# A change to a kernel

A Trainium2 kernel in raw Bass. Each change is traced through the code before it is run; then its result is given, and at the end why.

## The inputs

From the reference program:

~~~python
kernel_name = 'mk_gps_d1_gnn_r8_e88e23'
~~~

The reference program's inputs, by name, type and shape:

~~~text
x: float32 [6250, 256]
src: int32 [100000]
dst: int32 [100000]
L0_gnn_W1: float32 [256, 256]
L0_gnn_att_src1: float32 [4, 64]
L0_gnn_att_dst1: float32 [4, 64]
L0_gnn_b1: float32 [256]
L0_gnn_W2: float32 [256, 256]
L0_gnn_att_src2: float32 [4, 64]
L0_gnn_att_dst2: float32 [4, 64]
L0_gnn_b2: float32 [256]
L0_mix_Wqkv: float32 [1536, 256]
L0_mix_Wout: float32 [256, 512]
L0_mix_bout: float32 [256]
L0_ffn_gate_w: float32 [256, 16]
L0_ffn_gate_b: float32 [16]
L0_ffn_w1: float32 [16, 256, 512]
L0_ffn_b1: float32 [16, 512]
L0_ffn_w2: float32 [16, 512, 256]
L0_ffn_b2: float32 [16, 256]
L0_ffn_gamma: float32 [256]
L0_ffn_beta: float32 [256]
~~~

## The kernel

This version passes the check below. Parts that the changes do not touch are left out, as marked.

~~~python
from contextlib import ExitStack
import numpy as np
import concourse.bass as bass
from concourse import mybir
F32 = mybir.dt.float32
BF16 = mybir.dt.bfloat16
I32 = mybir.dt.int32
I16 = mybir.dt.int16
U32 = mybir.dt.uint32
ALU = mybir.AluOpType
ACT = mybir.ActivationFunctionType
AX = mybir.AxisListType
ds = bass.ds
P = 128
N = 6250
E = 100000
C = 256
H = 4
# ... lines 19 to 21 left out
KT = 8
CE = KT * P
SLOTS = 3
# ... lines 25 to 37 left out
NX = 16
FF = 512
A2 = 2 * N
XT = (A2 + NX * (P - 1)) // P
assert (E - FULL * CE) % KT == 0 and REST < P
def hold(eng, sem, value, tick):
    eng.wait_ge(sem, value)
    eng.sem_inc(tick, 1)
class Chain:
# ... lines 47 to 52 left out
    def hold(self, ins, tick):
        self.n += 1
        ins.then_inc(self.sem, 1)
        hold(self.eng, self.sem, self.base + self.n, tick)
# ... lines 57 to 60 left out
def skewed(eng, n, period, head, tail, stages):
# ... lines 62 to 65 left out
        for o, step in stages:
# ... lines 67 to 70 left out
    if turns:
        with eng.Fori(0, turns) as m:
            for r in range(period):
                for o, step in stages:
                    k = start + r - o
                    step(m * period + k, k % period, m + k // period)
# ... lines 77 to 79 left out
def tiles(eng, *stages):
    def told(step):
        return lambda i, q, u: step(i, q)
    skewed(eng, NT, BUFS, BUFS, 1, [(o, told(step)) for o, step in stages])
# ... lines 84 to 87 left out
def build(nc, a, out):
# ... lines 89 to 92 left out
    srcp = scratch("srcp", (NC * CE,), I32)
    codes_d = scratch("codes_d", (NC * CE,), I16)
    xnT_d = scratch("xnT_d", (NT, P, C))
    table = [scratch("table0", (NT * P, GW)), scratch("table1", (NT * P, GW))]
    xf_d = scratch("xf_d", ((NT + 1) * P, GW))
# ... lines 98 to 104 stand in the diff
        def stage(program, *args):
            own = []
            def sem(name):
                own.append(nc.alloc_semaphore(name=name))
                return own[-1]
            program(nc, *args, sem)
            nc.clear_and_free_semaphores(own)
            nc.all_engine_barrier()
        ident = sb("ident", [P, P])
# ... lines 114 to 118 left out
        landed = sb("landed", [1, 2, XT], I32)
# ... lines 120 to 122 left out
        acc = sb("acc", [P, NT + 3, GW])
        extra = acc[:, NT, 0:4 * (NT + 1)].rearrange("p (t c) -> p t c", c=4)
        with ExitStack() as gnn:
            identb = sb("identb", [P, P], BF16, gnn)
            iota = sb("iota", [P, P], BF16, gnn)
            mixM = sb("mixM", [P, 2, C], F32, gnn)
# ... lines 129 to 134 left out
            attention = (xnT_d, eps, wkvT, wq, woutT, zmix, sq, ks, vs, xnT, dotsT, mixM)
# ... lines 136 to 145 left out
            own = sb("own", [P, NT + 2, H], F32, gnn)
# ... lines 147 to 153 left out
            ahead = w1[:, 12:16].rearrange("p e k f -> p (e k f)")
            hidden = (a, table[1], ident, dtab, wext1, spare, w1[:, 7].rearrange("p k f -> p (k f)"))
# ... lines 156 to 161 left out
            with ExitStack() as edge:
                idx = sb("idx", [P, SLOTS, KT], I32, edge)
# ... lines 164 to 176 left out
    nc.clear_and_free_semaphores([weights_in, *firsts[0], *firsts[1]])
def prepare(nc, a, srcp, codes_d, partition, ident, identb, ones, iota, eps, code, lower, upper, first_tile, passes,
            acc, dtab, dotsT, wext, attention_weights, sem):
    with ExitStack() as ctx:
        def sb(name, shape, dt=F32):
            return ctx.enter_context(nc.sbuf_tensor(name, shape, dt))
# ... lines 183 to 215 left out
        psW = ctx.enter_context(nc.psum_tensor("pe_psW", [P, 512], F32))
# ... lines 217 to 354 left out
def project_inputs(nc, a, xnT_d, table, ident, eps, acc, dtab, wext, sem):
    with ExitStack() as ctx:
        def sb(name, shape, dt=F32):
            return ctx.enter_context(nc.sbuf_tensor(name, shape, dt))
        def pb(name, shape):
            return ctx.enter_context(nc.psum_tensor(name, shape, F32))
# ... lines 361 to 403 left out
        def _(act):
            def project(i, q):
# ... lines 406 to 423 left out
        def _(pe):
            def project(i, q):
# ... lines 426 to 450 left out
def bounds(nc, layer, ident, ones, acc, dtab, own, peak, parts, wide, srcp, table, idx, G, ahead, sem):
    with ExitStack() as ctx:
        def sb(name, shape, dt=F32):
            return ctx.enter_context(nc.sbuf_tensor(f"{name}_{layer}", shape, dt))
# ... lines 455 to 465 left out
        @block.sync
        def _(sp):
            sp.dma_start(idx[:, 0, :], srcp[0:CE].rearrange("(p t) -> p t", t=KT)).then_inc(ahead[0], 16)
        @block.gpsimd
        def _(pool):
# ... lines 471 to 477 stand in the diff
            full = acc[:, 0:NT - 1, C:GW].rearrange("p i h -> p h i")
            chain.link(dve.tensor_reduce(low[:], full, AX.X, ALU.min))
            chain.link(dve.tensor_reduce(ends[:, 0:H], full, AX.X, ALU.max))
            chain.link(dve.tensor_tensor(low[0:LAST, :], low[0:LAST, :], acc[0:LAST, NT - 1, C:GW], ALU.min))
            chain.link(dve.tensor_tensor(ends[0:LAST, 0:H], ends[0:LAST, 0:H], acc[0:LAST, NT - 1, C:GW], ALU.max))
            dve.tensor_scalar(ends[:, H:2 * H], low[:], -1.0, None, ALU.mult).then_inc(s["ends"], 1)
            dve.wait_ge(s["turned"], 1)
            chain.link(dve.tensor_reduce(head[:], ps[0:2 * H, 0:P], AX.X, ALU.max))
            dve.tensor_scalar(diag[:], ident[0:2 * H, 0:2 * H], head[:, 0:1], None, ALU.mult).then_inc(s["diagonal"], 1)
            chain.link(dve.tensor_tensor(own[:], acc[:, 0:NT + 2, C:GW], dtab[:, 0:NT + 2, :], ALU.add))
            dve.scalar_tensor_tensor(own[:], own[:], SLOPE, own[:], ALU.mult, ALU.max)
# ... lines 489 to 492 left out
            chain.link(dve.tensor_reduce(most[:], spread[:], AX.X, ALU.max))
            chain.link(dve.tensor_scalar(most[:], most[:], FAR, None, ALU.is_gt))
            dve.tensor_copy(wide[:], most[0:1, :])
            chain.link(dve.tensor_tensor(peak[:], dtab[:, 0:NT + 2, :], ends_all[:, 0:H].rearrange("p (o h) -> p o h", o=1).to_broadcast([P, NT + 2, H]), ALU.add))
# ... lines 497 to 507 left out
def maxima(nc, layer, srcp, table, ident, identb, iota, own, peak, parts, wide, windows, sem):
    with ExitStack() as ctx:
        def sb(name, shape, dt=F32):
            return ctx.enter_context(nc.sbuf_tensor(f"{name}_{layer}", shape, dt))
        def pb(name, shape, dt=F32):
            return ctx.enter_context(nc.psum_tensor(f"{name}_{layer}", shape, dt))
        code, code_r, lower, upper, first_tile, window_tile, passes = windows
        idx = sb("mx_idx", [P, KT], I32)
        dwin = sb("mx_dwin", [P, 6 * H], BF16)
# ... lines 517 to 521 left out
        hotT = sb("mx_hotT", [P, KT, P], BF16)
# ... lines 523 to 531 left out
        psD = pb("mx_psD", [P, 2 * KT, 3, H])
        psV = pb("mx_psV", [P, H, P])
        s = {n: sem(f"m{layer}_{n}") for n in ("idx_in", "dwin", "g_in", "pass", "hot", "turned", "hotT", "targets", "placed", "placedT",
                                               "read", "steps", "ends", "tick")}
        block = ctx.enter_context(nc.Block())
        def passes_over(eng, begin, step, end=None):
            rounds = eng.value_load(passes[0:1, 0:1], min_val=1, max_val=NT + 1)
# ... lines 539 to 547 left out
        def _(sp):
            def step(g, c):
                sp.wait_ge(s["read"], g + 1)
                sp.dma_start(idx[:], srcp[ds(c * CE, CE)].rearrange("(p t) -> p t", t=KT)).then_inc(s["idx_in"], 16)
# ... lines 552 to 554 left out
        def _(pool):
            def step(g, c):
                hold(pool, s["idx_in"], g * 16 + 16, s["tick"])
                for k in range(KT):
                    pool.indirect_dma_start(out=G[:, k, :], out_offset=None, in_=table,
                                            in_offset=bass.IndirectOffsetOnAxis(ap=idx[:, k:k + 1], axis=0)).then_inc(s["g_in"], 16)
# ... lines 561 to 563 left out
        def _(dve):
            chain = Chain(dve, s["steps"])
            STEPS = 10
            def step(g, c):
                chain.at(g * STEPS)
                tile = dve.value_load(window_tile[0:1, ds(c, 1)], min_val=0, max_val=NT)
                for k in range(KT):
                    dve.tensor_scalar(hot[:, k, :], iota[:], code_r[:, ds(c * KT + k, 1)], None, ALU.is_equal).then_inc(s["hot"], 1)
                blend(dve, chain, dwin[:], half[:], parts, tile, lower[:, ds(c, 1)], upper[:, ds(c, 1)]).then_inc(s["dwin"], 1)
                dve.wait_ge(s["hot"], g * KT + KT)
                chain.link(dve.tensor_scalar(away[:], hot[:], BIG, -BIG, ALU.mult, ALU.add))
                dve.wait_ge(s["targets"], g + 1)
                chain.link(dve.tensor_reduce(target[:], psD[:].rearrange("p (k g) c h -> p k g h c", g=2)[:, :, 0, :, :], AX.X, ALU.add))
                dve.wait_ge(s["g_in"], g * 16 * KT + 16 * KT)
                ins = dve.tensor_tensor(z[:], target[:], G[:, :, C:GW], ALU.add)
                chain.link(ins)
                dve.sem_inc(s["read"], 1)
                chain.link(dve.scalar_tensor_tensor(z[:], z[:], SLOPE, z[:], ALU.mult, ALU.max))
                for k in range(KT):
                    for h in range(H):
                        dve.scalar_tensor_tensor(placed[:, h, :], hot[:, k, :], z[:, k, h:h + 1], away[:, k, :], ALU.mult, ALU.add).then_inc(s["placed"], 1)
                    dve.wait_ge(s["placedT"], g * KT + k + 1)
                    ins = dve.tensor_reduce(found[:, k, :], psV[:], AX.X, ALU.max)
                    if k == KT - 1:
                        chain.link(ins)
                    else:
                        ins.then_inc(s["tick"], 1)
                chain.link(dve.tensor_reduce(best[:], found[:].rearrange("p k h -> p h k"), AX.X, ALU.max))
                chain.link(dve.tensor_scalar(mine[:, 0, :], best[:], lower[:, ds(c, 1)], far_lo[:, ds(c, 1)], ALU.mult, ALU.add))
                chain.link(dve.tensor_scalar(mine[:, 1, :], best[:], upper[:, ds(c, 1)], far_hi[:, ds(c, 1)], ALU.mult, ALU.add))
                chain.link(dve.tensor_tensor(peak[:, ds(tile, 2), :], peak[:, ds(tile, 2), :], mine[:], ALU.max))
                assert chain.n == STEPS
            def end(r):
# ... lines 597 to 599 left out
            with far(dve):
                dve.tensor_copy(code_r[:], code[:]).then_inc(s["pass"], 1)
                dve.tensor_copy(window_tile[:], first_tile[:]).then_inc(s["pass"], 1)
                dve.tensor_copy(peak[:], own[:]).then_inc(s["pass"], 1)
# ... lines 604 to 611 left out
        def _(act):
            def step(g, c):
                act.wait_ge(s["turned"], g + 1)
                act.activation(hotT[:], psT[:], ACT.Copy).then_inc(s["hotT"], 1)
# ... lines 616 to 618 left out
        def _(pe):
            def step(g, c):
                pe.wait_ge(s["hot"], g * KT + KT)
                for k in range(KT):
                    ins = pe.transpose(psT[:, k, :], hot[:, k, :], identb[:])
                ins.then_inc(s["turned"], 1)
                pe.wait_ge(s["hotT"], g + 1)
                pe.wait_ge(s["dwin"], g + 1)
                for k in range(KT):
                    ins = pe.matmul(psD[:, 2 * k:2 * k + 2, :, :].rearrange("p g c h -> p (g c h)"), hotT[:, k, :], dwin[:], start=True, stop=True)
                ins.then_inc(s["targets"], 1)
                for k in range(KT):
                    pe.wait_ge(s["placed"], (g * KT + k) * H + H)
                    for h in range(H):
                        ins = pe.transpose(psV[:, h, :], placed[:, h, :], ident[:])
                    ins.then_inc(s["placedT"], 1)
            with far(pe):
                passes_over(pe, lambda r: None, step)
def gat_edges(nc, layer, srcp, table, idx, G, ahead, codes_d, partition, iota, acc, own, peak, parts, windows, attention, last, sem):
    with ExitStack() as ctx:
        def sb(name, shape, dt=F32):
            return ctx.enter_context(nc.sbuf_tensor(f"{name}_{layer}", shape, dt))
        def pb(name, shape, dt=F32):
            return ctx.enter_context(nc.psum_tensor(f"{name}_{layer}", shape, dt))
        code, code_r, lower, upper, first_tile, window_tile, passes = windows
        dwin = sb("dwin", [P, SLOTS, 6 * H], BF16)
        half = sb("half", [P, SLOTS, 6 * H], BF16)
        scaled = sb("scaled", [P, 2, KT, GW])
        mark = sb("mark", [P, 1])
        hotf = sb("hotf", [P, SLOTS, KT, P])
        hotT = sb("hotT", [P, 2, KT, P], BF16)
        both = sb("both_e", [P, 2 * KT, H])
# ... lines 651 to 655 left out
        rden = sb("rden", [P, H])
        psA = pb("psA_e", [P, SLOTS, 512])
        if attention:
            xnT_d, eps, wkvT, wq, woutT, zmix, sq, ks, vs, xnT, dotsT, mixM = attention
            a, table_out, ident, dtab, wext, scratch, code_space = last
            ss = sb("ss", [P, 3, 2 * MH])
            rkv = sb("rkv", [P, MH])
            psDW = pb("psDW_e", [P, 512])
            psD, psW = psDW[:, 0:6 * KT * H].rearrange("p (k c h) -> p k c h", c=3, h=H), psDW[:, 256:256 + KT * H]
            psKV = pb("psKV", [P, 2, MI])
            psM = pb("psM", [P, 512])
            psF = pb("psF", [P, 512])
            hidden, hidT = scratch[:, 0:C], scratch[:, C:2 * C].rearrange("p (k f) -> p k f", k=2)
            bias = scratch[:, 2 * C:2 * C + 2]
# ... lines 670 to 676 stand in the diff
            psG = pb("psG", [P, 512])
            taken = [0]
            def part(n):
                taken[0] += n
                return scratch[:, taken[0] - n:taken[0]]
            early = w1e[:].rearrange("p a k f -> p (a k f)")
            x = [early[:, b * C:(b + 1) * C] for b in range(SLOTS)]
            xnT = [early[:, (SLOTS + b) * C:(SLOTS + b + 1) * C] for b in range(SLOTS)]
            codes = part(CE).bitcast(I16).rearrange("p (k f) -> p k f", k=2)
            hidden, xf, xfT, beta, gate = part(C), part(C), part(C), part(C), part(2 * NX).rearrange("p (k e) -> p k e", k=2)
# ... lines 687 to 689 left out
            st, mv, rs = part(6), part(2), part(3)
            masked = hotf[:].rearrange("p q k f -> p (q k f)")[:, 0:NT * NX].rearrange("p (t e) -> p t e", e=NX)
            number_i = sb("number_i", [P, NX], I32)
            number = sb("number", [P, NX])
            top = sb("top", [P, NT, 2])
# ... lines 695 to 703 stand in the diff
        else:
# ... lines 705 to 711 stand in the diff
        PER_STORE = 16 if attention else 32
        def chunks(eng, begin, end, *stages):
            rounds = eng.value_load(passes[0:1, 0:1], min_val=1, max_val=NT + 1)
            with eng.Fori(0, rounds) as r:
                def told(step):
                    return lambda c, k, u: step(r * NC + c, c, k % SLOTS, k % 2, r * len(range(k % SLOTS, NC, SLOTS)) + u * 2 + k // SLOTS)
                def tile_of(step):
                    def even(c, k, u):
                        if k % 2 == 0:
                            b = k // 2
                            step(r * NT + (u * SLOTS + b), u * SLOTS + b, b, r * len(range(b, NT, SLOTS)) + u)
                    return even
                begin(r)
                skewed(eng, NC, 2 * SLOTS, 2, 2, [(o, tile_of(step) if by_tile else told(step)) for o, step, *by_tile in stages])
                end(r)
            return rounds
        def nothing(r):
            pass
        def new_pass(eng):
            return lambda r: hold(eng, s["pass"], r * 3 + 3, s["tick"])
        def new_dest(eng):
            return lambda r: hold(eng, s["dests"], r + 1, s["tick"])
# ... lines 734 to 741 left out
        def _(sp):
            def next_load(r):
                hold(sp, s["logits"], r * NC + NC + SLOTS, s["tick"])
                sp.dma_start(idx[:, 0, :], srcp[0:CE].rearrange("(p t) -> p t", t=KT)).then_inc(s["idx_in0"], 16)
            def load(g, c, q, par, use):
# ... lines 747 to 749 left out
                sp.dma_start(idx[:, q, :], srcp[ds(c * CE, CE)].rearrange("(p t) -> p t", t=KT)).then_inc(s[f"idx_in{q}"], 16)
            def load_codes(g, c, q, par, use):
                hold(sp, s["hotT"], g + 1, s["tick"])
                sp.dma_start(codes[:, par, :], codes_d[ds(c * CE, CE)].rearrange("(o e) -> o e", o=1).to_broadcast([P, CE])).then_inc(s[f"codes_in{par}"], 16)
            sp.sem_inc(s["stored"], PER_STORE)
            if attention:
                for kc in range(2):
                    sp.dma_start(bias[:, kc:kc + 1], a["L0_gnn_b1"][kc * P:(kc + 1) * P].rearrange("(p o) -> p o", o=1)).then_inc(s["constants"], 16)
# ... lines 758 to 761 left out
                rounds = chunks(sp, new_pass(sp), next_load, (0, load), (-1, load_codes), (1, load_x, True))
            else:
                sp.dma_start(bias[0:1, 0:C], a["L0_gnn_b2"].rearrange("(o c) -> o c", o=1)).then_inc(s["constants"], 16)
                sp.dma_start(bias[0:1, C:2 * C], a["L0_mix_bout"].rearrange("(o c) -> o c", o=1)).then_inc(s["constants"], 16)
                sp.dma_start(beta, a["L0_ffn_beta"].rearrange("(o c) -> o c", o=1).to_broadcast([P, C])).then_inc(s["constants"], 16)
                sp.dma_start(gate, a["L0_ffn_gate_w"].rearrange("(k p) e -> p k e", p=P)).then_inc(s["constants"], 16)
                for rows in (xf_d, moe_d):
                    sp.dma_start(rows[NT * P:(NT + 1) * P, 0:C], mixM[:, 0, :]).then_inc(s["constants"], 16)
                sp.dma_start(gbias, a["L0_ffn_gate_b"].rearrange("(o e) -> o e", o=1).to_broadcast([P, NX])).then_inc(s["constants"], 16)
# ... lines 771 to 775 left out
                rounds = chunks(sp, new_pass(sp), next_load, (0, load), (-1, load_codes), (6, load_x, True))
            hold(sp, s["stored"], rounds * (PER_STORE * NT) + PER_STORE, s["tick"])
        @block.gpsimd
        def _(pool):
            steps = Chain(pool, s["dest_steps"])
            def dests():
                pool.tensor_scalar(dest[:], iota[0:1, 0:NT], behind[:, 0:1], float(NT + 2), ALU.add, ALU.min).then_inc(s["dests"], 1)
# ... lines 783 to 789 stand in the diff
                pool.wait_ge(s[f"idx_in{q}"], 16 * use + 16)
                hold(pool, s["scaled"], g + 1, s["tick"])
                gather_rows(q)
            def next_dests(r):
                hold(pool, s["idx_in0"], r * (16 * FIRST) + 16 * FIRST + 16, s["tick"])
                hold(pool, s["scaled"], r * NC + NC + SLOTS, s["tick"])
                gather_rows(0)
                hold(pool, s["stored"], r * (PER_STORE * NT) + PER_STORE * (NT + 1), s["tick"])
                pool.tensor_scalar(behind[:], behind[:], -SPREAD, None, ALU.add).then_inc(s["dest_steps"], 1)
                hold(pool, s["dest_steps"], r + 2, s["tick"])
                dests()
            if not attention:
                pool.iota(number_i[:], pattern=[[1, NX]], base=0, channel_multiplier=0).then_inc(s["number"], 1)
# ... lines 803 to 810 stand in the diff
            dve.sem_inc(s["scaled"], SLOTS)
# ... lines 812 to 817 stand in the diff
            dve.tensor_tensor(own[:], own[:], peak[:], ALU.subtract).then_inc(s["own"], 1)
            dve.wait_ge(s["own_weights"], 1)
            for h in range(H):
# ... lines 821 to 826 stand in the diff
            logit = Chain(dve, s["logit_steps"])
            target, maximum = (both[:].rearrange("p (k g) h -> p k g h", g=2)[:, :, g, :] for g in range(2))
            def one_hot(g, c, q, par, use):
                dve.wait_ge(s[f"codes_in{par}"], g * 8 - par * 8 + 16)
                dve.tensor_scalar(hotT[:, par, :, :].rearrange("p k f -> p (k f)"), codes[:, par, :], mark[:, 0:1], None, ALU.is_equal).then_inc(s["hotT"], 1)
                tile = dve.value_load(window_tile[0:1, ds(c, 1)], min_val=0, max_val=NT)
                chain.at(g * STEPS)
                blend(dve, chain, dwin[:, q, :], half[:, q, :], parts, tile, lower[:, ds(c, 1)], upper[:, ds(c, 1)]).then_inc(s["dwin"], 1)
# ... lines 835 to 850 stand in the diff
                f = G[:, q, :, 0:C].rearrange("p k (h c) -> p k h c", h=H)
                w = psW[:, 0:KT * H].rearrange("p (k h c) -> p k h c", k=KT, c=1).to_broadcast([P, KT, H, CH])
                dve.tensor_tensor(scaled[:, par, :, 0:C].rearrange("p k (h c) -> p k h c", h=H), f, w, ALU.mult).then_inc(s["scaled"], 1)
            def gain(g, c, q, par, use):
                first = dve.value_load(window_tile[0:1, ds(c, 1)], min_val=0, max_val=NT)
                dve.wait_ge(s["added"], g + 1 + SLOTS)
                for half_of, mask in enumerate((lower, upper)):
                    dve.wait_ge(s["acc"], g * 2 + 2 * SLOTS)
                    into = acc[:, ds(first + half_of, 1), :].rearrange("p o f -> p (o f)")
                    dve.scalar_tensor_tensor(into, psA[:, q, 0:GW], mask[:, ds(c, 1)], into, ALU.mult, ALU.add).then_inc(s["acc"], 1)
            def denominators(t, i, b, use):
                dve.wait_ge(s["hidden"], t + 1)
                if attention:
                    dve.wait_ge(s["out"], t * 2 + 2)
                hold(dve, s["acc"], t * 4 + (4 if isinstance(i, int) and i == NT - 1 else 6) + 2 * SLOTS, s["tick"])
                d = dest_of(dve, i)
                dve.reciprocal(rden[:], acc[:, ds(d, 1), C:GW].rearrange("p o h -> p (o h)")).then_inc(s["rden"], 1)
            def next_pass(r):
                dve.wait_ge(s["acc"], r * (2 * NC) + 2 * NC + 2 * SLOTS)
                dve.tensor_scalar(code_r[:], code_r[:], -SPREAD, None, ALU.add).then_inc(s["pass"], 1)
                dve.tensor_scalar(mark[:], mark[:], float(P), None, ALU.add).then_inc(s["pass"], 1)
                nears.at(r * 3 + 1)
                nears.link(dve.tensor_scalar(window_tile[:], window_tile[:], 1.0, closing[:, 0:1], ALU.add, ALU.max))
# ... lines 874 to 876 left out
            if attention:
                def sums(t, i, b, use):
                    dve.wait_ge(s["squared"], t + 1)
                    dve.tensor_reduce(ss[:, 0, :], sq.rearrange("p a (g d) -> p (a g) d", d=MD), AX.X, ALU.add).then_inc(s["kvsum"], 1)
                def keys(t, i, b, use):
# ... lines 882 to 885 left out
                    dve.wait_ge(s["dots"], t + SLOTS)
                    dve.tensor_tensor(ks.rearrange("p (g d) -> p g d", d=MD), psKV[:, 0, :].rearrange("p (g d) -> p g d", d=MD),
                                      rkv[:].rearrange("p (g d) -> p g d", d=1).to_broadcast([P, MH, MD]), ALU.mult).then_inc(s["ks"], 1)
# ... lines 889 to 891 left out
                rounds = chunks(dve, both_new(dve), next_pass, (1, edge_logits), (1, placed), (1, edge_scale), (6, keys, True), (-1, one_hot), (3, gain), (5, denominators, True), (5, sums, True))
                hold(dve, s["dots"], rounds * NT + SLOTS, s["tick"])
                for hp in range(4):
                    for h in range(2):
                        dve.tensor_scalar(dotsT[h * MD:(h + 1) * MD, hp, h * MD:(h + 1) * MD], psM[h * MD:(h + 1) * MD, hp * P + h * MD:hp * P + (h + 1) * MD],
                                          1.0 / N, None, ALU.mult).then_inc(s["end"], 1)
                dve.wait_ge(s["end"], 9)
                dve.tensor_copy(zmix.rearrange("p k f -> p (k f)"), psKV[:].rearrange("p a f -> p (a f)")).then_inc(s["end"], 1)
                dve.wait_ge(s["end"], 11)
                dve.tensor_copy(mixM[:].rearrange("p k f -> p (k f)"), psM[:, 0:2 * C])
            else:
# ... lines 903 to 919 left out
                dve.wait_ge(s["constants"], 112)
                dve.tensor_tensor(bias[0:1, 0:C], bias[0:1, 0:C], bias[0:1, C:2 * C], ALU.add).then_inc(s["bias"], 1)
                dve.memset(acc[:, NT + 2, :], 4.0).then_inc(s["yb"], 1)
                rounds = chunks(dve, both_new(dve), next_pass, (1, edge_logits), (1, placed), (8, scales, True), (1, edge_scale), (-1, one_hot), (3, gain), (5, denominators, True), (7, stats, True), (7, with_beta, True))
# ... lines 924 to 946 left out
        def _(act):
            act.sem_inc(s["hidden"], 1)
            act.wait_ge(s["own"], 1)
            act.activation(acc[:, 0:NT, C:GW], own[:, 0:NT, :], ACT.Exp).then_inc(s["own_weights"], 1)
            def exps(g, c, q, par, use):
                act.wait_ge(s["logits"], g + 1 + SLOTS)
                act.wait_ge(s["added"], g + SLOTS - 1)
                act.activation(scaled[:, par, :, C:GW], t[:], ACT.Exp).then_inc(s["weights"], 1)
                act.activation(psW[:, 0:KT * H].rearrange("p (k h) -> p k h", h=H), t[:], ACT.Exp).then_inc(s["weights"], 1)
            def divide(t, i, b, use):
                d = dest_of(act, i)
                act.wait_ge(s["rden"], t + 1)
                if not attention:
                    act.wait_ge(s["yb"], t + 1)
                act.wait_ge(s["fin_turned" if attention else "mixed"], t + (1 if attention else SLOTS))
                for h in range(H):
                    ins = act.activation(hidden[:, h * CH:(h + 1) * CH], acc[:, ds(d, 1), h * CH:(h + 1) * CH].rearrange("p o f -> p (o f)"), ACT.Copy, scale=rden[:, h:h + 1])
                ins.then_inc(s["hidden"], 1)
            if attention:
                def squares(t, i, b, use):
                    act.wait_ge(s["keys_ps"], t + 1 + SLOTS)
                    act.wait_ge(s["values_ps"], t + 1 + SLOTS)
                    act.wait_ge(s["kvsum"], t + 1)
                    act.activation(sq, psKV[:], ACT.Square).then_inc(s["squared"], 1)
                    act.wait_ge(s["dots"], t + 1)
# ... lines 972 to 975 left out
                def relu(t, i, b, use):
                    act.wait_ge(s["fin_turned"], t + 2)
# ... lines 978 to 981 left out
                def copies(t, i, b, use):
# ... lines 983 to 985 left out
                    act.wait_ge(s["hidden"], t + (2 if isinstance(i, int) and i == NT - 1 else 3))
# ... lines 987 to 994 left out
                act.wait_ge(s["constants"], 32)
                chunks(act, new_dest(act), nothing, (9, store, True), (6, roots, True), (1, exps), (6, divide, True), (5, squares, True), (7, relu, True), (8, copies, True))
            else:
                act.wait_ge(s["codes_in1"], 16)
                act.wait_ge(s["idx_in2"], 16)
# ... lines 1000 to 1004 left out
                def normalise(t, i, b, use):
                    act.wait_ge(s["scale"], t + 1)
                    act.wait_ge(s["fin_turned"], t + 1)
                    act.wait_ge(s["stored"], t * 32 + 32)
                    act.activation(xf, psY[:, 0:C], ACT.Identity, bias=rs[:, 2:3], scale=rs[:, 1:2]).then_inc(s["xf"], 1)
                def xf_turned(t, i, b, use):
                    act.wait_ge(s["fin_turned"], t + 2)
                    act.wait_ge(s["gated"], t + 1)
                    act.activation(xfT, psX[:, 0:2 * P], ACT.Copy).then_inc(s["xfT"], 1)
                def gates(t, i, b, use):
# ... lines 1015 to 1023 left out
                chunks(act, new_dest(act), nothing, (9, store, True), (8, root, True), (1, exps), (13, gates, True), (11, xf_turned, True), (6, divide, True), (8, normalise, True))
# ... lines 1025 to 1027 left out
        def _(pe):
            pe.sem_inc(s["added"], SLOTS)
            pe.sem_inc(s["fin_turned"], 1)
            def targets(g, c, q, par, use):
                pe.wait_ge(s["dwin"], g + 1)
                pe.wait_ge(s["hotT"], g + 3)
                pe.wait_ge(s["target_read"], g + 1)
                if attention and later(c, 1):
                    pe.wait_ge(s["scaled"], g + SLOTS)
# ... lines 1037 to 1059 stand in the diff
                pe.wait_ge(s["scaled"], g + 1 + SLOTS)
                pe.wait_ge(s["acc"], g * 2 + 2)
                for k in range(KT):
                    ins = pe.matmul(psA[:, q, 0:GW], hotf[:, q, k, :], scaled[:, par, k, :], start=(k == 0), stop=(k == KT - 1))
                ins.then_inc(s["added"], 1)
            if attention:
# ... lines 1066 to 1076 left out
                def dots(t, i, b, use):
# ... lines 1078 to 1083 left out
                    ins.then_inc(s["dots"], 1)
                def fin_turn(t, i, b, use):
                    pe.wait_ge(s["hidden"], t + 2)
                    pe.wait_ge(s["out"], t * 2 + 4)
                    for kc in range(2):
                        ins = pe.transpose(psF[:, kc * P:(kc + 1) * P], hidden[:, kc * P:(kc + 1) * P], ident[:])
                    ins.then_inc(s["fin_turned"], 1)
                def project(t, i, b, use):
                    pe.wait_ge(s["relu"], t + 1)
                    for kc in range(2):
                        ins = pe.matmul(psF[:, 0:HW], hidT[:, kc, :], wext[:, kc, :], start=(kc == 0), stop=(kc == 1))
                    ins.then_inc(s["projected"], 1)
                pe.sem_inc(s["dots"], SLOTS)
# ... lines 1097 to 1103 stand in the diff
                    ins = pe.matmul(psKV[:, hp // 2, (hp % 2) * C:(hp % 2 + 1) * C], dotsT[:, hp, :], woutT[:, hp, :], start=True, stop=True)
                ins.then_inc(s["end"], 1)
                pe.wait_ge(s["end"], 10)
                for kc in range(2):
                    for hp in range(4):
                        ins = pe.matmul(psM[:, kc * C:(kc + 1) * C], wq[:, hp, kc * P:(kc + 1) * P], zmix[:, hp, :], start=(hp == 0), stop=(hp == 3))
                ins.then_inc(s["end"], 1)
            else:
                def mix(t, i, b, use):
                    pe.wait_ge(s[f"x_in{b}"], 32 * use + 32)
                    pe.wait_ge(s["hidden"], t + 2)
                    pe.wait_ge(s["xf"], t + 1)
                    for kc in range(2):
                        pe.matmul(psY[:, 0:C], xnT[b][:, kc * P:(kc + 1) * P], mixM[:, kc, :], start=(kc == 0), stop=False)
                    pe.matmul(psY[:, 0:C], ident[:], x[b], start=False, stop=False)
                    pe.matmul(psY[:, 0:C], ones[0:1, :], bias[0:1, 0:C], start=False, stop=False)
                    pe.matmul(psY[:, 0:C], ident[:], hidden, start=False, stop=True).then_inc(s["mixed"], 1)
                def fin_turn(t, i, b, use):
# ... lines 1122 to 1125 left out
                    ins.then_inc(s["fin_turned"], 1)
                def gates(t, i, b, use):
                    pe.wait_ge(s["xfT"], t + 2)
                    pe.wait_ge(s["gate_logits"], t + 1)
                    for kc in range(2):
                        ins = pe.matmul(psG[:, 0:NX], xfT[:, kc * P:(kc + 1) * P], gate[:, kc, :], start=(kc == 0), stop=(kc == 1))
                    ins.then_inc(s["gated"], 1)
                pe.sem_inc(s["mixed"], SLOTS)
# ... lines 1134 to 1141 stand in the diff
            return ctx.enter_context(nc.sbuf_tensor(name, shape, dt))
        GROUP = 3
        groups = [range(g, min(g + GROUP, NT)) for g in range(0, NT, GROUP)]
        rest = w1e[:].rearrange("p a k f -> p (a k f)")[:, NT * 2 * NX:]
        b1, across, before, number = rest[0:NX * FF // P, 0:P], rest[:, P:2 * P], rest[:, 2 * P:3 * P], rest[:, 3 * P:3 * P + NT]
        work = sb("order_work", [P, 4 * NT * NX])
        size = NT * NX
        rank, both = (work[:, o:o + size].rearrange("p (t e) -> p t e", e=NX) for o in (0, 3 * size))
        total, carry = (work[:, o:o + size].rearrange("p (e t) -> p e t", t=NT) for o in (size, 2 * size))
        picked = both
# ... lines 1152 to 1159 left out
        columns = sb("xcolumns", [NX, 2])
        before_i = sb("xbefore_i", [1, XT], I32)
        earlier, idle = acc[0:1, NT + 1, 0:XT], acc[0:1, NT + 1, XT:2 * XT]
# ... lines 1163 to 1176 left out
        s = {n: sem("o_" + n) for n in ("consts", "steps", "both", "ranked", "pads", "slots", "places", "tokens", "listed", "b1", "b1T", "extra",
# ... lines 1178 to 1199 left out
        def _(pool):
            pool.memset(before, 1.0).then_inc(s["pads"], 1)
            pool.iota(across_i[:], pattern=[[1, P]], base=0, channel_multiplier=0).then_inc(s["consts"], 1)
            pool.iota(number_i[:], pattern=[[P, NT]], base=1, channel_multiplier=1).then_inc(s["consts"], 1)
# ... lines 1204 to 1207 left out
        def _(dve):
# ... lines 1209 to 1213 left out
            end = hot[:, NT - 1, :, :].rearrange("p s e -> p (s e)")
            chain.link(dve.tensor_scalar(end, end, before[:, LAST:LAST + 1], None, ALU.mult))
            chain.link(dve.tensor_tensor(both, hot[:, :, 0, :], hot[:, :, 1, :], ALU.add))
            dve.sem_inc(s["both"], 1)
# ... lines 1218 to 1246 left out
            for g, group in enumerate(groups):
# ... lines 1248 to 1250 left out
                for into, width, at, told in ((places, XT, tile, "places"), (slots, P, slot, "slots")):
                    dve.tensor_tensor(into[:, g % 2, 0:n, :], across[:, 0:width].rearrange("p (m f) -> p m f", m=1).to_broadcast([P, n, width]),
                                      at[:, lo:hi, :].rearrange("p t (k f) -> p (t k) f", f=1).to_broadcast([P, n, width]), ALU.is_equal).then_inc(s[told], 1)
                if g == 2:
                    dve.wait_ge(s["column"], 1)
                    chain.link(dve.tensor_copy(columns[:], psE[0:NX, 0:P + 1:P]))
                    dve.tensor_scalar(past[:], across[0:NX, 0:XT], columns[:, 0:1], None, ALU.is_ge).then_inc(s["past"], 1)
# ... lines 1258 to 1298 left out
def experts(nc, a, xf_d, moe_d, spare_d, ident, expert, expert_f, token, landed, w1, w1e, w2, b1T, acc, weights_in, sem):
    with ExitStack() as ctx:
        def sb(name, shape, dt=F32):
            return ctx.enter_context(nc.sbuf_tensor(name, shape, dt))
        def pb(name):
            return ctx.enter_context(nc.psum_tensor(name, [P, 2, 512], F32))
# ... lines 1305 to 1411 left out
        def _(pool):
            def gather(j, q):
                hold(pool, s["source"], j + 1, s["tick"])
                pool.indirect_dma_start(out=x[:, q, :], out_offset=None, in_=xf_d,
                                        in_offset=bass.IndirectOffsetOnAxis(ap=source[:, q:q + 1], axis=0)).then_inc(s[f"x{q}"], 16)
# ... lines 1417 to 1429 left out
def finish(nc, a, moe_d, out, eps, ident, acc, sem):
    with ExitStack() as ctx:
        def sb(name, shape, dt=F32):
            return ctx.enter_context(nc.sbuf_tensor(name, shape, dt))
# ... lines 1434 to 1534 left out
~~~

## The check

Each version is built for the chip and then run in the instruction-level simulator with its race detector on. The run must end, and the outputs must be finite and agree with the reference within bounds. A version can fail by a data race, a semaphore race, a deadlock, NaN or inf, wrong values, a read of memory that it has not written, or a refusal by the build. The simulator fills memory that was never written with NaN and refuses most reads of bytes that still belong to an earlier tile.

## Change 1, to the kernel above

~~~diff
--- before.py
+++ after.py
@@ -98,7 +98,7 @@
     moe_d = scratch("moe_d", ((NT + 1) * P, C))
     spare_d = scratch("spare_d", (2, P, P))
     weights_in = nc.alloc_semaphore(name="weights_in")
-    firsts = [(nc.alloc_semaphore(name=f"ahead{l}_idx_in0"), nc.alloc_semaphore(name=f"ahead{l}_g_half0"), nc.alloc_semaphore(name=f"ahead{l}_g_in0")) for l in range(2)]
+    firsts = [(nc.alloc_semaphore(name=f"ahead{l}_idx_in0"), nc.alloc_semaphore(name=f"ahead{l}_g_in0")) for l in range(2)]
     with ExitStack() as top:
         def sb(name, shape, dt=F32, ctx=top):
             return ctx.enter_context(nc.sbuf_tensor(name, shape, dt))
@@ -471,7 +471,7 @@
             pool.wait_ge(ahead[0], 16)
             for k in range(KT):
                 pool.indirect_dma_start(out=G[:, 0, k, :], out_offset=None, in_=table,
-                                        in_offset=bass.IndirectOffsetOnAxis(ap=idx[:, 0, k:k + 1], axis=0)).then_inc(ahead[1 + 2 * k // KT], 16)
+                                        in_offset=bass.IndirectOffsetOnAxis(ap=idx[:, 0, k:k + 1], axis=0)).then_inc(ahead[1], 16)
         @block.vector
         def _(dve):
             chain = Chain(dve, s["steps"])
@@ -670,7 +670,8 @@
             codes = code_space.bitcast(I16).rearrange("p (k f) -> p k f", k=2)
         else:
             a, xnT_d, xf_d, moe_d, ident, ones, eps, mixM, pair_hot, extra, w1, w1e, weights_in, scratch = last
-            psD = pb("psD_e", [P, 2 * KT, 3, H])
+            psD_bank = pb("psD_e", [P, 512])
+            psD = psD_bank[:, 0:6 * KT * H].rearrange("p (k c h) -> p k c h", c=3, h=H)
             psW = pb("psW_e", [P, KT * H])
             psY = pb("psY", [P, 512])
             psX = pb("psX2", [P, 512])
@@ -695,9 +696,9 @@
             which = sb("which", [P, NT, 2])
             gap = sb("gap", [P, NT])
             one = sb("one", [P, NT])
-        names = ["idx_in1", "idx_in2", "g_half1", "g_half2", "g_in1", "g_in2", "codes_in0", "codes_in1", "hotT", "hotf", "targets", "dwin", "own", "own_weights",
+        names = ["idx_in1", "idx_in2", "g_in1", "g_in2", "codes_in0", "codes_in1", "hotT", "hotf", "targets", "dwin", "own", "own_weights",
                  "own_terms", "target_read", "logits", "weights", "scaled", "added", "acc", "pass", "dests", "dest_steps", "vsteps", "logit_steps", "tick",
-                 "nears", "constants", "rden", "hidden", "fin_turned", "end"]
+                 "nears", "columns", "constants", "rden", "hidden", "fin_turned", "end"]
         if attention:
             names += ["xn_in0", "xn_in1", "xn_in2", "keys_ps", "values_ps", "squared", "kvsum", "kvroot", "ks", "vs", "dots", "key",
                       "relu", "projected", "out", "stored"]
@@ -705,7 +706,7 @@
             names += ["x_in0", "x_in1", "x_in2", "mixed", "halves", "moments", "yb", "root", "inverse", "scale", "xf", "stored", "xfT", "gated",
                       "gate_logits", "number", "gap", "exp", "bias"]
         s = {n: sem(f"g{layer}_{n}") for n in names}
-        s["idx_in0"], s["g_half0"], s["g_in0"] = ahead
+        s["idx_in0"], s["g_in0"] = ahead
         FIRST = len(range(0, NC, SLOTS))
         block = ctx.enter_context(nc.Block())
         assert NC == 2 * NT
@@ -783,7 +784,7 @@
             def gather_rows(q):
                 for k in range(KT):
                     pool.indirect_dma_start(out=G[:, q, k, :], out_offset=None, in_=table,
-                                            in_offset=bass.IndirectOffsetOnAxis(ap=idx[:, q, k:k + 1], axis=0)).then_inc(s[f"g_half{q}" if 2 * k < KT else f"g_in{q}"], 16)
+                                            in_offset=bass.IndirectOffsetOnAxis(ap=idx[:, q, k:k + 1], axis=0)).then_inc(s[f"g_in{q}"], 16)
             def gather(g, c, q, par, use):
                 if isinstance(c, int) and c == 0:
                     return
@@ -803,8 +804,7 @@
             steps.link(pool.tensor_scalar(behind[:], passes[:], -1.0, SPREAD, ALU.add, ALU.mult))
             dests()
             rounds = chunks(pool, nothing, next_dests, (0, gather))
-            for landed in (s["g_half0"], s["g_in0"]):
-                hold(pool, landed, rounds * (8 * KT * FIRST) + 8 * KT, s["tick"])
+            hold(pool, s["g_in0"], rounds * (16 * KT * FIRST) + 16 * KT, s["tick"])
         @block.vector
         def _(dve):
             dve.sem_inc(s["logits"], SLOTS)
@@ -812,6 +812,8 @@
             dve.sem_inc(s["target_read"], 1)
             dve.sem_inc(s["acc"], 2 * SLOTS)
             dve.sem_inc(s["hotT"], 2)
+            for q in range(SLOTS):
+                dve.tensor_copy(psA[:, q, 512 - P:512], iota[:]).then_inc(s["columns"], 1)
             dve.tensor_copy(mark[:], partition[:]).then_inc(s["pass"], 1)
             dve.tensor_copy(code_r[:], code[:]).then_inc(s["pass"], 1)
             dve.tensor_copy(window_tile[:], first_tile[:]).then_inc(s["pass"], 1)
@@ -821,6 +823,7 @@
                 f = acc[:, 0:NT, h * CH:(h + 1) * CH]
                 dve.tensor_tensor(f, f, acc[:, 0:NT, C + h:C + h + 1].to_broadcast([P, NT, CH]), ALU.mult).then_inc(s["own_terms"], 1)
             dve.wait_ge(s["own_terms"], H)
+            dve.wait_ge(s["columns"], SLOTS)
             chain, nears = Chain(dve, s["vsteps"]), Chain(dve, s["nears"])
             nears.link(dve.tensor_scalar(closing[:], passes[:], -SPREAD, NT + 2 * SPREAD, ALU.mult, ALU.add))
             STEPS = 1
@@ -835,16 +838,15 @@
             def edge_logits(g, c, q, par, use):
                 logit.at(g * 2)
                 dve.wait_ge(s["targets"], g + 1)
-                dve.tensor_reduce(both[:], (psD if attention else psD[:]).rearrange("p k c h -> p k h c"), AX.X, ALU.add).then_inc(s["target_read"], 1)
+                dve.tensor_reduce(both[:], psD.rearrange("p k c h -> p k h c"), AX.X, ALU.add).then_inc(s["target_read"], 1)
                 dve.wait_ge(s["target_read"], g + 2)
-                dve.wait_ge(s[f"g_half{q}"], 8 * KT * use + 8 * KT)
-                dve.wait_ge(s[f"g_in{q}"], 8 * KT * use + 8 * KT)
+                dve.wait_ge(s[f"g_in{q}"], 16 * KT * use + 16 * KT)
                 logit.link(dve.tensor_tensor(z[:], target, G[:, q, :, C:GW], ALU.add))
                 logit.link(dve.scalar_tensor_tensor(z[:], z[:], SLOPE, z[:], ALU.mult, ALU.max))
                 dve.tensor_tensor(t[:], z[:], maximum, ALU.subtract).then_inc(s["logits"], 1)
             def placed(g, c, q, par, use):
                 dve.wait_ge(s["added"], g + 1)
-                dve.tensor_tensor(hotf[:, q, :, :], iota[:].rearrange("p (k f) -> p k f", k=1).to_broadcast([P, KT, P]),
+                dve.tensor_tensor(hotf[:, q, :, :], psA[:, q, 512 - P:512].rearrange("p (k f) -> p k f", k=1).to_broadcast([P, KT, P]),
                                   code_r[:, ds(c * KT, KT)].rearrange("p (k f) -> p k f", f=1).to_broadcast([P, KT, P]), ALU.is_equal).then_inc(s["hotf"], 1)
             def edge_scale(g, c, q, par, use):
                 dve.wait_ge(s["weights"], g * 2 + 2)
@@ -1037,23 +1039,17 @@
                 for k in range(KT):
                     ins = pe.matmul(psD[:, 2 * k:2 * k + 2, :, :].rearrange("p g c h -> p (g c h)"), hotT[:, par, k, :], dwin[:, q, :], start=True, stop=True)
                 ins.then_inc(s["targets"], 1)
-            idle_rhs = wext[:, 0, 0:C] if attention else mixM[:, 0, :]
-            def spare_products(q, n):
-                for _ in range(n):
-                    pe.matmul(psA[:, q, 0:C], ident[:], idle_rhs, start=True, stop=True)
-            def while_gathered(landed, n):
-                def step(g, c, q, par, use):
-                    pe.wait_ge(s["acc"], g * 2 + 2)
-                    pe.wait_ge(s[f"{landed}{q}"], 16 * KT // 2 * use + 16 * KT // 2)
-                    spare_products(q, n)
-                return step
             def after_logits(g, c, q, par, use):
                 pe.wait_ge(s["logits"], g + 1 + SLOTS)
+                if not attention:
+                    for _ in range(2):
+                        pe.matmul(psD_bank[:, 256:256 + C], ident[:], mixM[:, 0, :], start=True, stop=True)
             def after_placed(n):
                 def step(g, c, q, par, use):
                     pe.wait_ge(s["acc"], g * 2 + 2)
                     pe.wait_ge(s["hotf"], g + 1)
-                    spare_products(q, n)
+                    for _ in range(n):
+                        pe.matmul(psA[:, q, 0:C], ident[:], wext[:, 0, 0:C] if attention else mixM[:, 0, :], start=True, stop=True)
                 return step
             def add(g, c, q, par, use):
                 pe.wait_ge(s["hotf"], g + 1)
@@ -1097,7 +1093,7 @@
                 pe.sem_inc(s["values_ps"], SLOTS)
                 pe.sem_inc(s["keys_ps"], SLOTS)
                 pe.sem_inc(s["projected"], 1)
-                chunks(pe, nothing, nothing, (1, targets), (2, add), (7, fin_turn, True), (7, dots, True), (8, project, True), (1, while_gathered("g_half", 1)),
+                chunks(pe, nothing, nothing, (1, targets), (2, add), (7, fin_turn, True), (7, dots, True), (8, project, True),
                        (1, after_logits), (5, keys, True), (4, values, True), (1, after_placed(2)))
                 pe.wait_ge(s["end"], 8)
                 for hp in range(4):
@@ -1134,8 +1130,8 @@
                 pe.sem_inc(s["gated"], 1)
                 pe.wait_ge(s["constants"], 112)
                 pe.wait_ge(s["bias"], 1)
-                chunks(pe, nothing, nothing, (1, targets), (2, add), (12, gates, True), (10, fin_turn, True), (1, while_gathered("g_half", 2)), (7, mix, True),
-                       (1, while_gathered("g_in", 2)), (1, after_logits), (1, after_placed(3)))
+                chunks(pe, nothing, nothing, (1, targets), (2, add), (12, gates, True), (10, fin_turn, True), (7, mix, True),
+                       (1, after_logits), (1, after_placed(3)))
 def order(nc, a, xf_d, ident, ones, hot, extra, token, expert_f, expert, landed, acc, w1, w1e, w2, b1T, weights_in, sem):
     with ExitStack() as ctx:
         def sb(name, shape, dt=F32):
~~~

### Trace

1. Hunks in order.
   - `firsts`: each layer drops `g_half0`, leaving a pair.
   - `bounds`: all eight gathers increment `ahead[1]`.
   - Second-layer PSUM: `psD_bank` is [P, 512], and `psD` becomes a view of columns 0..191.
   - Names: `g_half1` and `g_half2` go, `columns` arrives; `ahead` is unpacked into two.
   - `gather_rows` and the final hold of `pool` use `g_in` alone.
   - DVE prologue: `iota` is copied to columns 384..511 of each `psA` bank, with a wait on `columns`.
   - `edge_logits`: the reduce takes `psD` as an AP, and one gather wait replaces two.
   - `placed` reads the iota copy in `psA`.
   - PE: `while_gathered` is removed; `after_logits` gains two matmuls into `psD_bank[:, 256:512]` in the second layer; `after_placed` spells out its matmuls. Both `chunks` lists lose the removed stages.

2. Names and pairs. `firsts` has two entries per layer, and the closing `*firsts[0], *firsts[1]` accepts any length. `bounds` indexes `ahead[0]` and `ahead[1]`; `gat_edges` unpacks two. No printed line still names `g_half`. `names` holds `columns`, so `s["columns"]` exists. The number of semaphores goes down. The call lines that pass `ahead` are left out and stay untouched.

3. Does the merged gather count add up? N = 6250 gives NT = 49, NC = 98, FIRST = len(range(0, 98, 3)) = 33. `bounds` adds 8 × 16 = 128. The first trip has c = 0, use = 0: `gather` returns and DVE waits for `16 * 8 * 0 + 128` = 128. Chunk 3 has q = 0, use = 1: wait 256, after 8 more gathers. Chunk 96 has use 32: wait 33 × 128 = 4224. Then `next_dests` gathers slot 0 again, giving 4352, and one round ends with a hold on 1 × 4224 + 128 = 4352. Round 1, chunk 0 has use 33 and waits for 4352. For q = 1, chunks 1, 4, ..., 97 are 33 batches, the last wait being 4224. All counts agree.

4. Can a later batch's increments fill an earlier wait on the shared `g_in`? The Trainium skill warns under DMA that two transfers in flight on one semaphore can satisfy a wait early. Here every wait is for the full total of all batches issued so far on that slot. The next batch on slot q comes only after `hold(pool, s["scaled"], g + 1, ...)`. `scaled` starts at 3, so for g = 3 it needs `edge_scale(0)`, which DVE issues after its own `g_in0` wait for chunk 0. The hold in `next_dests`, `r * NC + NC + SLOTS`, requires every `edge_scale` of the pass. No partial count is ever waited for, so the merged semaphore is sound.

5. PSUM room. The second layer has `psA` 3 banks, `psD_bank` 1, `psW` 1, `psY`, `psX` and `psG` 3: eight banks. Before, `psD` was 768 bytes. Could it have shared a bank with `psW`, so that growth displaces something? In the second layer ACT writes `psW` with no PE wait against `targets` (the `scaled` wait is `if attention`), so the passing version needs them in separate banks. A full bank for `psD_bank` then costs nothing. The attention layer's total, 3 + 1 + 2 + 1 + 1 = 8, is unchanged.

6. Are the new operands legal? `tensor_copy` writes fp32 into PSUM, a 4-byte dtype, from the bf16 `iota`. `placed` has one tensor input in PSUM and one, `code_r`, in SBUF, which is within the one-PSUM-input rule. The view is [P, 1, 128] broadcast to [P, 8, 128], the same shape as before. The numbers 0..127 are exact in both dtypes, so `is_equal` gives the same result. `psD.rearrange` works on an AP in both layers, and the slice in `targets` keeps four dims. The new matmuls have a 128-column `ident` and a 256-column `mixM[:, 0, :]`, output 256..511 inside the bank.

7. Do the iota columns survive the matmuls? `add` writes `psA[:, q, 0:GW]`, and `acc` places H = 4 columns at C:GW, so GW = 260. `after_placed` writes 0..255. Both are below 384. `start=True` clears the `has_written` bits of the bank, not the data, and bytes that the matmul does not write keep their value and stay readable by DVE. No matmul accumulates on 384..511. The printed lines contain no other writer of `psA`; some stage bodies are left out.

8. Is the iota written before the first read? DVE issues three copies, each with an increment, then `dve.wait_ge(s["columns"], SLOTS)` before `chunks`. That also closes the same-engine read-after-write, which issue order would not. PE's first access to `psA` is `after_placed` of chunk 0, behind `hotf` >= 1, which only `placed(0)` provides. The early PE writes from `while_gathered` are gone.

9. Does DVE's read of bank q in `placed(g)` meet a PE write to that bank? `placed` waits `added >= g + 1`, with `added` starting at 3. For g = 0, 1, 2 PE has written nothing in that slot. For g = 3 the wait is 4, so `add(0)` is complete; PE issues `after_placed(0)` at offset 1 and `add(0)` at offset 2, and matmuls complete in program order. PE's next writes to slot 0 are `after_placed(3)`, behind `hotf >= 4`. DVE's prologue raises no `hotf`, so 4 means `placed(3)` finished. For g = 97, q = 1: `added >= 98` means 95 adds, indices 0..94, and 94 is the same slot. In round 1, g = 98 has q = 0 by its c = 0, whereas the last slot-0 chunk was 96.

10. That round boundary needs its own count. `added >= 99` means 96 adds, indices 0..95; `add(96)` on bank 0 is not covered by it. The tail matters: `next_pass` is run by DVE between rounds and waits `acc >= 2 * 98 + 6`, so every `gain` of the pass has completed, and `gain(97)` waits `added >= 98 + 3`, meaning all 98 adds. So `placed` of the next round starts with PE's adds finished. PE's next write on bank 0 again needs `hotf >= 99`.

11. `gain` also reads bank q, in DVE order. PE's `after_placed(g)` keeps `acc >= g * 2 + 2`: with the initial 6, that is 2g − 4 gain steps, so the gains through g − 3 are done. `add` has the same wait. Removing `while_gathered` takes away its `acc` and gather waits, but `add` and `after_placed` carry their own, and no later PE stage reads `G`.

12. Do the spare products in `psD_bank` collide with DVE? `after_logits(g)` waits `logits >= g + 4`, the completion of `edge_logits(g)`, whose reduce of `psD` finished earlier behind `target_read >= g + 2`. The next reduce needs `targets >= g + 2`, raised by `targets(g+1)`, which PE issues a turn later than both spare products. Completion in order puts them before that reduce. ACT's `psW` is in another bank. Columns 256..511 are never read. In the attention layer, where `psW` sits at 256.., the `if not attention` keeps the writes out.

13. Deadlock? Only waits were removed on PE; the added wait on `columns` depends on DVE's own earlier copies. No cycle is added.

14. Weighing. No fault is found in the printed lines. The riskiest new access is DVE's read of `psA[:, q, 384:512]` beside PE writes to the same bank; it is closed by `dve.wait_ge(s["added"], g + 1)` in front and `pe.wait_ge(s["hotf"], g + 1)` behind, with `next_pass` at the round boundary. The remaining doubt is in left-out lines that might use the tail of `psA`. The forecast is a pass.

Verdict before the run: it passes the check (chance of passing: 88 in 100).

### Result

The version passed the check. It also gave the right result on a Trainium2 chip.

## Why change 1 passed

A near version failed with a data race:

~~~text
PsumBankConflict: PSUM bank conflict (core 0): Activation WRITE(psDW_e_0) and the earlier DVE READ(psDW_e_0) both use PSUM bank 3, partitions 0-31, and nothing orders them: the earlier instruction is DVE instruction #326 and engine Activation is only synchronized with DVE instructions through #325.
Prior Instruction I-2773 : DVE TensorTensor wait:S[g0_added]>=R[DVE_tmp_2706] out=[dt.float32@hotf_0_set:[[3072, 128], [1, 1024]]] in=[dt.float32@psDW_e_0_set+384:[[512, 128], [0, 8], [1, 128]], dt.float32@code_r_set:[[784, 128], [1, 8], [0, 128]]] op=AluOpType.is_equal  update:S[g0_hotf]++1
[cut]
~~~

From that version to this one (the hunks that bear on the fault; 10 others are left out):

~~~diff
--- before.py
+++ after.py
@@ -663,5 +663,4 @@
             psDW = pb("psDW_e", [P, 512])
             psD, psW = psDW[:, 0:6 * KT * H].rearrange("p (k c h) -> p k c h", c=3, h=H), psDW[:, 256:256 + KT * H]
-            columns = psDW[:, 256 + P:256 + 2 * P]
             psKV = pb("psKV", [P, 2, MI])
             psM = pb("psM", [P, 512])
@@ -672,7 +671,7 @@
         else:
             a, xnT_d, xf_d, moe_d, ident, ones, eps, mixM, pair_hot, extra, w1, w1e, weights_in, scratch = last
-            psD = pb("psD_e", [P, 2 * KT, 3, H])
-            psW = pb("psW_e", [P, 512])
-            columns = psW[:, P:2 * P]
+            psD_bank = pb("psD_e", [P, 512])
+            psD = psD_bank[:, 0:6 * KT * H].rearrange("p (k c h) -> p k c h", c=3, h=H)
+            psW = pb("psW_e", [P, KT * H])
             psY = pb("psY", [P, 512])
             psX = pb("psX2", [P, 512])
@@ -815,5 +813,6 @@
             dve.sem_inc(s["acc"], 2 * SLOTS)
             dve.sem_inc(s["hotT"], 2)
-            dve.tensor_copy(columns, iota[:]).then_inc(s["columns"], 1)
+            for q in range(SLOTS):
+                dve.tensor_copy(psA[:, q, 512 - P:512], iota[:]).then_inc(s["columns"], 1)
             dve.tensor_copy(mark[:], partition[:]).then_inc(s["pass"], 1)
             dve.tensor_copy(code_r[:], code[:]).then_inc(s["pass"], 1)
@@ -825,5 +824,5 @@
                 dve.tensor_tensor(f, f, acc[:, 0:NT, C + h:C + h + 1].to_broadcast([P, NT, CH]), ALU.mult).then_inc(s["own_terms"], 1)
             dve.wait_ge(s["own_terms"], H)
-            dve.wait_ge(s["columns"], 1)
+            dve.wait_ge(s["columns"], SLOTS)
             chain, nears = Chain(dve, s["vsteps"]), Chain(dve, s["nears"])
             nears.link(dve.tensor_scalar(closing[:], passes[:], -SPREAD, NT + 2 * SPREAD, ALU.mult, ALU.add))
@@ -849,5 +847,5 @@
             def placed(g, c, q, par, use):
                 dve.wait_ge(s["added"], g + 1)
-                dve.tensor_tensor(hotf[:, q, :, :], columns.rearrange("p (k f) -> p k f", k=1).to_broadcast([P, KT, P]),
+                dve.tensor_tensor(hotf[:, q, :, :], psA[:, q, 512 - P:512].rearrange("p (k f) -> p k f", k=1).to_broadcast([P, KT, P]),
                                   code_r[:, ds(c * KT, KT)].rearrange("p (k f) -> p k f", f=1).to_broadcast([P, KT, P]), ALU.is_equal).then_inc(s["hotf"], 1)
             def edge_scale(g, c, q, par, use):
~~~

The easiest break was the PSUM bank from which `placed` reads its iota copy. In the near version `columns` was `psDW[:, 256 + P:256 + 2 * P]`, in the bank that also holds `psW`. ACT's `exps` waits for `logits >= g + 1 + SLOTS`. That covers DVE only through the subtraction at the end of `edge_logits`. `placed` follows it on DVE and reports only on `hotf`, for which `exps` does not wait. The message says this: DVE is ordered "through #325", while the read is #326, a TensorTensor reading `psDW_e_0_set+384` and updating `g0_hotf`. The Activation write is likely the `psW` exponential.

Here `placed` reads `psA[:, q, 512 - P:512]`, a bank that no printed ACT line touches. PE does write it, and both sides are ordered. `dve.wait_ge(s["added"], g + 1)` puts the read after `add(g - 3)`. `pe.wait_ge(s["hotf"], g + 1)` keeps PE's next writes behind the read. Between rounds, `next_pass` waits until every gain, hence every add, is done.

The deciding rule comes from the PSUM skill page and the message: two engines must be ordered per bank and quadrant, even at disjoint columns. The same page keeps the copies alive, since `start=True` clears bits and not data.

The trace in hindsight. Steps 7 to 10 decided it: they place the copies outside columns 0..259 and order PE against `placed` in both directions. One false step, harmless: step 13 says "Only waits were removed on PE". PE also lost the `spare_products` matmuls of `while_gathered`, and `after_logits` gained two matmuls in the second layer. The counts in steps 3, 4, 9, 10, 11 and 12 recount correctly. The trace never set `placed` beside ACT's `psW` write, the pair that failed in the near version; step 7's lack of another `psA` writer covers it here. Step 5 guessed the bank allocation and the unprinted MI, and step 6 guessed the unprinted contents of `iota`; the pass settles these for the simulator, and the chip result was also right.

To carry over. When a constant operand is moved into spare columns of a PSUM bank, list every engine that touches that bank and check that its wait covers the new reader itself, not merely the instruction before it on the same engine.
